# A change to a kernel

A Trainium2 kernel in raw Bass. Each change is traced through the code before it is run; then its result is given, and at the end why.

## The inputs

From the reference program:

~~~python
kernel_name = 'mk_xattn_seq_d2_seqx_r4_999e5a'
~~~

The reference program's inputs, by name, type and shape:

~~~text
x: float32 [1, 2048, 256]
ctx_768: float32 [1, 1601, 192]
L0_xattn_W_proj: float32 [192, 256]
L0_xattn_b_proj: float32 [256]
L0_xattn_g_state: float32 [256]
L0_xattn_beta_state: float32 [256]
L0_xattn_g_input: float32 [256]
L0_xattn_beta_input: float32 [256]
L0_xattn_g_out: float32 [256]
L0_xattn_beta_out: float32 [256]
L0_xattn_W_u: float32 [512, 256]
L0_xattn_b_u: float32 [256]
L0_xattn_W_r: float32 [512, 256]
L0_xattn_b_r: float32 [256]
L0_xattn_W_n: float32 [512, 256]
L0_xattn_b_n: float32 [256]
L1_xattn_ln1_g: float32 [256]
L1_xattn_ln1_b: float32 [256]
L1_xattn_ln2_g: float32 [256]
L1_xattn_ln2_b: float32 [256]
L1_xattn_ln3_g: float32 [256]
L1_xattn_ln3_b: float32 [256]
L1_xattn_sa_wq: float32 [256, 256]
L1_xattn_sa_bq: float32 [256]
L1_xattn_sa_wk: float32 [256, 256]
L1_xattn_sa_bk: float32 [256]
L1_xattn_sa_wv: float32 [256, 256]
L1_xattn_sa_bv: float32 [256]
L1_xattn_sa_wo: float32 [256, 256]
L1_xattn_sa_bo: float32 [256]
L1_xattn_ca_wq: float32 [256, 256]
L1_xattn_ca_bq: float32 [256]
L1_xattn_ca_wk: float32 [256, 192]
L1_xattn_ca_bk: float32 [256]
L1_xattn_ca_wv: float32 [256, 192]
L1_xattn_ca_bv: float32 [256]
L1_xattn_ca_wo: float32 [256, 256]
L1_xattn_ca_bo: float32 [256]
L1_xattn_mlp_w1: float32 [1024, 256]
L1_xattn_mlp_b1: float32 [1024]
L1_xattn_mlp_w2: float32 [256, 1024]
L1_xattn_mlp_b2: float32 [256]
~~~

## The kernel

This version passes the check below. Parts that the changes do not touch are left out, as marked.

~~~python
from contextlib import ExitStack
import numpy as np
import concourse.bass as bass
from concourse import mybir
F32 = mybir.dt.float32
F32R = mybir.dt.float32r
I32 = mybir.dt.int32
ALU = mybir.AluOpType
ACT = mybir.ActivationFunctionType
AX = mybir.AxisListType.X
P = 128
T = 2048
L = 1601
D = 256
CTX = 192
TILES = T // P
CHUNK = 512
CHUNKS = T // CHUNK
TPC = CHUNK // P
LT = -(-L // P)
LLAST = L - (LT - 1) * P
HEADS, HD = 16, 16
# ... lines 23 to 25 left out
HID = 4 * D
# ... lines 27 to 29 left out
NPART = 2
# ... lines 31 to 33 left out
HALF = 64
LPAD = L + 3
CW = CTX + 1
SUM = CTX - P
LAG = 2
RING = 4
# ... lines 40 to 52 left out
ROWS0 = ["L0_xattn_b_u", "L0_xattn_b_n", "L0_xattn_g_out", "L0_xattn_beta_out"]
# ... lines 54 to 72 left out
class Map:
# ... lines 74 to 80 left out
    def put(self, name, shape, dt, off):
        return self.nc.alloc_sbuf_tensor_at(name, shape, dt, offset=off)
    def new(self, name, shape, dt):
        return self.put(name, shape, dt, self.region(int(np.prod(shape[1:])) * 4))
# ... lines 85 to 91 left out
def wait(eng, s, value):
    if not isinstance(value, int) or value > 0:
        eng.wait_ge(s, value)
# ... lines 95 to 100 left out
def build(nc, ctx, d, out):
    def sem(name):
        return ctx.enter_context(nc.semaphore(name))
    m = Map(nc, -(-nc.sbuf_base // 32) * 32, nc.sbuf_usable_end)
# ... lines 105 to 110 stand in the diff
    small = m.new("small", [P, 288], F32)
    flag = m.new("flag", [1, 3], I32)
# ... lines 113 to 121 left out
    oW1 = m.region(2 * HID * 4)
# ... lines 123 to 139 left out
    SQ = s.new("SQ", [P, 2, CHUNK], F32)
    PARTS = s.new("PARTS", [P, 2, NPART, CHUNK], F32)
    R = s.new("R", [HEADS, CHUNK], F32)
    CAWQ = s.new("CAWQ", [P, 2, D], F32)
# ... lines 144 to 149 stand in the diff
    ctxT = s.new("ctxT", [P, 2, LPAD], F32)
    WQ = s.new("WQ", [P, 2, D], F32)
    s = Map(nc, oKST + 2 * T * 4, oV)
    CHI = s.new("CHI", [P, 2, LPAD], F32)
    CLO = s.new("CLO", [P, 2, LPAD], F32)
    CN = s.new("CN", [P, LT, 2 * CW], F32)
    WN = s.new("WN", [P, 2, D + 1], F32)
    QP = [m.put("QP0", [P, 4, CHUNK], F32, oP + 4 * CHUNK * 4), m.put("QP1", [P, 4, CHUNK], F32, oKST)]
    OC = m.put("OC", [P, 2, CHUNK], F32, oKST + 4 * CHUNK * 4)
    assert 6 * CHUNK <= 2 * LPAD
    PH = m.put("PH", [P, RING, CHUNK], F32, oV + T * 8)
    PL = m.put("PL", [P, RING, CHUNK], F32, oV + T * 8 + RING * CHUNK * 4)
    PEXP = m.put("PEXP", [P, RING, CHUNK], F32, oV + T * 8 + RING * CHUNK * 4)
    CAKV = m.put("CAKV", [P, 2, 2, D], F32, oP)
    CABV = m.put("CABV", [P, D], F32, oP + 4 * D * 4)
# ... lines 165 to 171 left out
    CN32 = m.put("CN32", [P, LT, CW], F32, oON)
# ... lines 173 to 180 left out
    PS = ctx.enter_context(nc.psum_tensor("PS", [P, 8, CHUNK], F32))
# ... lines 182 to 187 left out
    def col(name, c=0):
        i = 2 * COLS.index(name) + c
        return cols[:, i:i + 1]
# ... lines 191 to 194 left out
    BRH, NEGM, RS0, STAT, AG, NVAR, NA, NB, NY, NI = 0, 2, 8, 10, 40, 50, 54, 58, 62, 66
    KM, KMT, NCF, QM, QMT, TB, FM, MX = 70, 80, 82, 84, 92, 94, 97, 128
    AGX, NYX, MXP, NMX = 192, 224, 256, 272
    def sm(o, n=1, p=P):
        return small[0:p, o:o + n]
# ... lines 200 to 209 left out
    S = {n: sem(n) for n in names}
    CTX_PARTS = ((0, 2 * CHUNK), (2 * CHUNK, L - 2 * CHUNK))
    s_ctx = [sem(f"ctx_loaded{i}") for i in range(len(CTX_PARTS))]
# ... lines 213 to 222 left out
    NKS = (TILES, LT)
    KEYS = (T, L)
# ... lines 225 to 243 stand in the diff
        ks, qs = ([(kind, n * CHUNK, CHUNK, mm) for mm in range(2)] for kind in "kq")
        norms = [("norm", CHUNKS + 2 * n + i, CHUNK, 0) for i in range(2)]
        stage3.append([(10 * n + i,) + e for i, e in
# ... lines 247 to 261 left out
    def tile_at(k, behind):
        return k - behind if 0 <= k - behind < TILES else None
# ... lines 264 to 270 stand in the diff
        j = k % TPC
        if j == 0 or k // TPC + 1 >= CHUNKS:
# ... lines 273 to 283 stand in the diff
            return KPARTS[:, mm], S[f"k_parts_stored{mm}"], (i - CHUNKS) // 2
        n = i if i < CHUNKS else CHUNKS + (i - CHUNKS) // 2 if i < 3 * CHUNKS else i - CHUNKS
        return PARTS[:, mm], S[f"parts_stored{mm}"], n
    def wait_parts_stored(eng, n, kind=""):
        for mm in range(2):
            eng.wait_ge(S[f"{kind}parts_stored{mm}"], 16 * n)
    def events(a, first):
        NK = NKS[a]
# ... lines 292 to 314 left out
    @block.sync
    def _(sp):
# ... lines 317 to 335 stand in the diff
        sp.dma_start(headsum[:], d["headsum"]).then_inc(S["const_loaded"], 16)
        sp.dma_start(ident[:], d["ident"]).then_inc(S["const_loaded"], 16)
        sp.dma_start(spread[:], d["spread"]).then_inc(S["const_loaded"], 16)
        for i in range(len(ROWS0)):
            sp.dma_start(rows0[:, i, :], d["rows0"][i, :].partition_broadcast(P)).then_inc(S["const_loaded"], 16)
        sp.dma_start(WN[:, 0, :], d["Wr1"][0:P, :]).then_inc(S["w0_loaded"], 16)
        sp.dma_start(WN[0:SUM + 1, 1, :], d["Wr1"][P:CW, :]).then_inc(S["w0_loaded"], 16)
        sp.dma_start(X[:], d["x"].rearrange("(n p) d -> p n d", p=P)).then_inc(S["x_loaded"], 16)
        sp.dma_start(od, d["ones"]).then_inc(S["rows1_loaded"], 16)
        for i in range(len(ROWS1)):
            sp.dma_start(rows1[:, i, :], d["rows1"][i, :].partition_broadcast(P)).then_inc(S["rows1_loaded"], 16)
        for i, n in enumerate(("saq", "sak", "sav")):
            sp.dma_start(SAW[:, i], d[n].rearrange("(c p) n -> p c n", p=P)).then_inc(S["saw_loaded"], 16)
# ... lines 349 to 355 stand in the diff
            for odd in range(2):
                sp.dma_start(stack[odd * HALF + SROW:odd * HALF + NROW, pairs.start * T:pairs.stop * T],
                             od[:, pairs.start * T:pairs.stop * T]).then_inc(s_to, 16)
        def load_keys(g, cols_, s_to):
            for b, part in enumerate(KBLOCK):
                rows = kd[0][part, g * GH * HD:(g + 1) * GH * HD, cols_] \
                    .rearrange("(j two d) n -> two d j n", two=2, d=HD)
                for odd in range(2):
                    at_ = odd * HALF + b * HD
                    sp.dma_start(KST[0][at_:at_ + HD, 2 * g:2 * g + 2, cols_], rows[odd]).then_inc(s_to, 16)
# ... lines 366 to 480 left out
    def _(gp):
        gp.memset(ctxT[:, :, L:LPAD], 0.0).then_inc(S["pads_cleared"], 1)
# ... lines 483 to 489 stand in the diff
            buffer, stored, _ = part_buffer(u if place is None else place)
            gp.wait_ge(S["parts_ready"], u + 1)
            gp.sem_inc(S["pool_stepped"], 1)
            gp.dma_start(dst[:, mm * P:(mm + 1) * P, bass.ds(n, w)].rearrange("r p n -> p r n"),
                         buffer[:, :, 0:w]).then_inc(stored, 16)
        def store_shift(i, a, n):
            gp.wait_ge(S["shift_ready"], i + 1)
            gp.sem_inc(S["pool_stepped"], 1)
            gp.dma_start(sd[a][:, :, bass.ds(n, CHUNK)].rearrange("r h n -> h r n"), Rp[:]) \
                .then_inc(S["shift_stored"], 16)
        gp.wait_ge(S["ctx_taken_dve"], LT)
        gp.dma_start(vd, V[:, 0:LT].rearrange("p k h e -> p (k h e)")).then_inc(S["v_cross_stored"], 16)
# ... lines 502 to 504 left out
        gp.wait_ge(S["w0_loaded"], 80)
        gp.tensor_scalar(W0[:, 2, 0:2, :], W0[:, 2, 0:2, :], 0.5, None, ALU.mult).then_inc(S["w0_halved"], 1)
        for i in range(CHUNKS):
            if i == 1:
                gp.wait_ge(S["l0_pv"], STEPS)
                gp.memset(V[:, TILES // 2:TILES], 1.0).then_inc(S["v_cleared"], 1)
# ... lines 511 to 519 left out
        with gp.Fori(0, CHUNKS - 1) as c:
            for tt in range(TPC):
                gp.wait_ge(A[1]["out_ready"], c * TPC + tt + 1)
                gp.sem_inc(S["pool_stepped"], 1)
                gp.dma_start(out[bass.ds((c * TPC + tt) * P, P), :], XH[:, tt, :]) \
                    .then_inc(S["out_stored"], 16)
# ... lines 526 to 535 stand in the diff
            wait(act, stored, 16 * before)
# ... lines 537 to 543 stand in the diff
            q = QP[b % 2]
            if mm == 0:
                act.activation(q[:, 0, :].bitcast(F32R), PS[:, bank, :], ACT.Identity).then_inc(S["l0_q_hi"], 1)
            else:
                act.activation(q[0:HALF, 3, :].bitcast(F32R), PS[0:HALF, bank, :], ACT.Identity)
                act.activation(q[:, 2, :].bitcast(F32R), PS[:, bank, :], ACT.Identity).then_inc(S["l0_q_hi"], 1)
        def shift_row(b):
# ... lines 551 to 558 stand in the diff
            for c in range(2):
                ins = act.activation(CHI[:, c, n:n + w].bitcast(F32R), ctxT[:, c, n:n + w], ACT.Identity)
            ins.then_inc(S["ctx_hi"], 1)
# ... lines 562 to 578 stand in the diff
            act.wait_ge(S["ln1_T"], i + 1)
            for c in range(2):
# ... lines 581 to 589 left out
        def exps(n):
            kr = key_rows(1, n % LT)
            act.wait_ge(S["l0_scores"], n + 1)
            if n == 0:
                act.wait_ge(S["v_cross_stored"], 16)
            wait(act, S["l0_pv"], n + 1 - RING)
            act.activation(PH[0:kr, n % RING, :].bitcast(F32R), PS[0:kr, n % 2, :], ACT.Exp, scale=SCALE0)
            act.activation(PEXP[0:kr, n % RING, :], PS[0:kr, n % 2, :], ACT.Exp, scale=SCALE0) \
                .then_inc(S["l0_exp"], 1)
# ... lines 599 to 612 left out
        def state_hat(i):
            if i is None:
                return
            if i == 0:
                act.wait_ge(S["x_normed"], 1)
            act.activation(XHS[:, i % 2, 0, :], X[:, i, :], ACT.Identity, scale=sm(NYX + i), bias=sm(NMX + i))
# ... lines 619 to 628 left out
        def slot(k):
# ... lines 630 to 632 left out
            if b >= CHUNKS:
# ... lines 634 to 644 left out
                    candidate(g)
                qkv(LATE.get(k, ()))
# ... lines 647 to 667 stand in the diff
                    state_hat(tile_at(k, 3))
# ... lines 669 to 677 stand in the diff
                    candidate(g)
            if h is not None:
# ... lines 680 to 684 left out
        for a in range(2):
# ... lines 686 to 690 left out
            def chunk(c, first):
                for t in range(steps):
                    kr = key_rows(a, t % NK)
# ... lines 694 to 708 left out
            if a == 1:
# ... lines 710 to 720 left out
                for n in range(2 * units):
# ... lines 722 to 725 left out
                    act.activation(HIDT[:, i, half * END:(half + 1) * END],
                                   PS[:, END_HIDDEN[n % len(END_HIDDEN)], 0:END], ACT.Gelu,
                                   bias=col("L1_xattn_mlp_b1", i)).then_inc(at["unit_taken"], 1)
    @block.tensor
    def _(pe):
# ... lines 731 to 738 stand in the diff
        def take(bank, *released):
            if bank in held:
                pe.wait_ge(*held[bank])
            held[bank] = released
        def q_unit(b, mm):
            if mm == 0:
                pe.wait_ge(S["xt_loaded"], 16 * (b + 2))
            take(q_bank(b, mm), S["l0_q_lo"], 2 * b + mm + 1)
            for c in range(2):
                ins = pe.matmul(PS[:, q_bank(b, mm), :], WQ[:, c, mm * P:(mm + 1) * P], XT[:, c, :],
# ... lines 749 to 760 stand in the diff
            pe.matmul(PS[:, bank, 0:w], q[:, 0, tt * P:(tt + 1) * P].bitcast(F32R),
                      CHI[:, 0, n:n + w].bitcast(F32R), start=True, stop=False)
            pe.matmul(PS[:, bank, 0:w], q[:, 2, tt * P:(tt + 1) * P].bitcast(F32R),
                      CHI[:, 1, n:n + w].bitcast(F32R), start=False, stop=True).then_inc(S["l0_max"], 1)
        def max_rows(b):
            pe.wait_ge(S["l0_negmax"], b + 1)
            take(rows_bank(b), S["l0_shift"], b + 1)
            for tt in range(TPC):
# ... lines 769 to 802 stand in the diff
            for c in range(2):
                ins = pe.transpose(PS[:, 2, c * P:(c + 1) * P], XH1[:, i % 2, c * P:(c + 1) * P], ident[:])
            ins.then_inc(S["ln1_T"], 1)
        def qkv(entries):
            for u, kind, n, w, mm in entries:
                bank = qkv_bank(u)
# ... lines 809 to 822 left out
        def l0_scores(n):
            b, kt = divmod(n, LT)
            kr, q = key_rows(1, kt), QP[b % 2]
            keys = slice(kt * P, kt * P + kr)
            if n == 0:
                pe.wait_ge(S["ctx_lo"], 1)
# ... lines 829 to 832 left out
            out_ = PS[0:kr, n % 2, :]
            pe.matmul(out_, CHI[:, 0, keys].bitcast(F32R), q[:, 0, :].bitcast(F32R), start=True, stop=False)
            pe.matmul(out_, CHI[:, 0, keys].bitcast(F32R), q[:, 1, :].bitcast(F32R), start=False, stop=False)
            pe.matmul(out_, CLO[:, 0, keys].bitcast(F32R), q[:, 0, :].bitcast(F32R), start=False, stop=False)
# ... lines 837 to 846 stand in the diff
                for bank in (4, 5):
                    take(bank, S["l0_oc"], b + 1)
            hi, lo = PH[0:kr, n % RING, :].bitcast(F32R), PL[0:kr, n % RING, :].bitcast(F32R)
# ... lines 850 to 855 left out
        def route(i):
# ... lines 857 to 862 stand in the diff
            pe.matmul(PS[:, 6, 0:D + 1], OC[0:SUM + 1, 1, tt * P:(tt + 1) * P], WN[0:SUM + 1, 1, :],
# ... lines 864 to 871 left out
        def gates(i):
            pe.wait_ge(S["l0_concat"], i + 1)
            wait(pe, S["l0_candz"], i)
# ... lines 875 to 973 left out
        for a in range(2):
# ... lines 975 to 984 left out
            def general(f):
# ... lines 986 to 988 left out
                def one(c):
                    for g in range(GROUPS):
                        pe.wait_ge(G[f]["q"], 16 * QLOADS * (c * GROUPS + g + 1))
                        for j in range(GH):
                            for tt in range(TPC):
                                if g or j or tt:
                                    pe.wait_ge(G[f]["max"], (c * GROUPS + g) * GH * TPC + j * TPC + tt)
                                lo, pair = (j % 2) * HALF, 2 * g + j // 2
# ... lines 997 to 1026 left out
            def scores(c, n, first):
                h = c * steps * 2 + n
                t, half = n // 2, n % 2
                g, kt = t // NK, t % NK
                kr = key_rows(a, kt)
# ... lines 1032 to 1044 left out
                for jj in range(2):
                    lo = jj * HALF
# ... lines 1047 to 1050 left out
            def pv(c, t):
                g, kt = t // NK, t % NK
                kr = key_rows(a, kt)
# ... lines 1054 to 1077 left out
            def piece(kind, i, q, part, at=at):
                first, last = part == 0, part == PARTS_OF[kind] - 1
                def share(n):
                    w = n // PARTS_OF[kind]
                    return range(part * w, (part + 1) * w)
                if kind == "y":
                    if i == 0 and first:
                        pe.wait_ge(at["normed"], (q + 1) * GP)
                        pe.wait_ge(at["wop"], 16)
                    for g in share(GP):
                        ins = pe.matmul(PS[:, 7, 0:D], ONF[:, g, i * P:(i + 1) * P], WOP[:, g, :],
                                        start=(g == 0), stop=(g == GP - 1))
                    if last:
                        ins.then_inc(at["y"], 1)
                if kind == "h":
                    pe.wait_ge(at["hat"], q + 1)
                    for tt in range(TPC):
                        ins = pe.transpose(PS[:, 7, tt * P:(tt + 1) * P],
                                           XH[:, tt, i * P:(i + 1) * P], ident[:])
                    ins.then_inc(at["hT"], 1)
                if kind in ("u", "m"):
                    if first:
                        pe.wait_ge(at["hc"], 2 * q + 2)
                    for c in share(2):
                        ins = pe.matmul(PS[:, 7, :], (CAWQ if kind == "u" else W1)[:, c, i * P:(i + 1) * P],
                                        HC[:, c, :], start=(c == 0), stop=(c == 1))
                    if last:
                        ins.then_inc(at["unit"], 1)
                if kind == "n":
                    norm(3 * CHUNKS + q, CHUNK, 7, share(2))
                if kind == "o":
                    if first:
                        pe.wait_ge(at["gelu"], q + 1)
                    for k in share(HID // P):
                        ins = pe.matmul(PS[:, 7, 0:D], HIDT[:, k, i * P:(i + 1) * P], W2[:, k, :],
                                        start=(k == 0), stop=(k == HID // P - 1))
                    if last:
                        ins.then_inc(at["mlp"], 1)
# ... lines 1116 to 1199 left out
    def _(ve):
# ... lines 1201 to 1219 left out
        def two(dst, src, link):
            link(ve.tensor_copy(dst[0].bitcast(F32R), src))
            return ve.tensor_tensor(dst[1].bitcast(F32R), src, dst[0], ALU.subtract)
# ... lines 1223 to 1229 stand in the diff
            ve.wait_ge(S["parts_ready"], u + 1)
        def lower_parts(u, w, mm):
            ve.wait_ge(S["squares"], u + 1)
            hi, lo = (part_buffer(u)[0][:, r, 0:w] for r in range(NPART))
            ve.tensor_tensor(lo.bitcast(F32R), lo, hi, ALU.subtract).then_inc(S["parts_ready"], 1)
            ve.wait_ge(S["parts_ready"], u + 1)
        def k_norm(i, a, n, w, bank=6):
            ve.wait_ge(S["norms"], i + 1)
            ve.tensor_reduce(sm(KM + 4 * a + n, 1, HEADS), PS[0:HEADS, bank, 0:w], AX, ALU.max) \
                .then_inc(S["norms_taken"], 1)
            ve.wait_ge(S["norms_taken"], i + 1)
            if n == CHUNKS - 1:
                ch(ve.tensor_reduce(sm(KMT + a, 1, HEADS), sm(KM + 4 * a, 4, HEADS), AX, ALU.max))
                ch(ve.tensor_scalar(sm(NCF + a, 1, HEADS), sm(KMT + a, 1, HEADS), -1.0 / (2 * AMGM), None,
                                    ALU.mult))
# ... lines 1245 to 1248 left out
        def q_norm(i, n, bank):
# ... lines 1250 to 1252 left out
            ve.tensor_reduce(small[0:HEADS, bass.ds(QM + n, 1)], PS[0:HEADS, bank, :], AX, ALU.max) \
                .then_inc(S["norms_taken"], 1)
            ve.wait_ge(S["norms_taken"], i + 1)
            shift_rows(CHUNKS + n)
        def v_features(n, kr):
            return V[0:kr, n, :, :].rearrange("p (b r) (q e) -> p b (r q) e", r=2, e=HD)[:, :, 0:4:3, :]
        def q_lo(b, mm):
            ve.wait_ge(S["l0_q_hi"], 2 * b + mm + 1)
            bank, q = q_bank(b, mm), QP[b % 2]
            if mm == 0:
                ins = ve.tensor_tensor(q[:, 1, :].bitcast(F32R), PS[:, bank, :], q[:, 0, :], ALU.subtract)
            else:
                ins = ve.tensor_tensor(q[HALF:P, 2, :].bitcast(F32R), PS[HALF:P, bank, :], q[HALF:P, 2, :],
# ... lines 1266 to 1311 stand in the diff
            for i in tiles:
                ins = ve.bn_stats(sm(96 + 6 * i, 6), X[:, i, :])
            ch(ins)
            if tiles.stop < TILES:
                return
            for i in range(TILES):
                ins = ve.bn_aggr(sm(AGX + 2 * i, 2), sm(96 + 6 * i, 6))
            ch(ins)
            rsqrt(TILES, ch, ag=AGX, y=sm(NYX, TILES), tmp=(128, 144, 160, 176))
            mean = sm(AGX, 2 * TILES).rearrange("p (n two) -> p n two", two=2)[:, :, 0:1].rearrange("p n o -> p (n o)")
            ve.scalar_tensor_tensor(out=sm(NMX, TILES), in0=mean, scalar=-1.0, in1=sm(NYX, TILES),
                                    op0=ALU.mult, op1=ALU.mult).then_inc(S["x_normed"], 1)
# ... lines 1324 to 1327 left out
        def qkv(entries):
            for u, kind, n, w, mm in entries:
# ... lines 1330 to 1334 left out
                elif kind == "norm":
# ... lines 1336 to 1338 left out
                    ve.tensor_reduce(sm(QM + c, 1, HEADS), PS[0:HEADS, qkv_bank(u), :], AX, ALU.max) \
                        .then_inc(S["norms_taken"], 1)
                    ve.wait_ge(S["norms_taken"], n + 1)
                elif kind == "v":
# ... lines 1343 to 1346 left out
                    if n == TILES // 2:
                        ve.wait_ge(S["v_cleared"], 2)
                    ve.tensor_tensor(v_features(n, P),
                                     PS[:, qkv_bank(u), 0:D].rearrange("p (b r e) -> p b r e", r=2, e=HD),
                                     row("L1_xattn_sa_bv").rearrange("p (b r e) -> p b r e", r=2, e=HD),
                                     ALU.add).then_inc(S["v_unit_taken"], 1)
                else:
                    lower_parts(SQK + 4 * (n // CHUNK) + 2 * "kq".index(kind) + mm, w, mm)
        def lower(n):
            kr = key_rows(1, n % LT)
            ve.wait_ge(S["l0_exp"], n + 1)
            ve.tensor_tensor(PL[0:kr, n % RING, :].bitcast(F32R), PEXP[0:kr, n % RING, :], PH[0:kr, n % RING, :],
                             ALU.subtract).then_inc(S["l0_lo"], 1)
        def norms(r, f, h):
# ... lines 1361 to 1409 left out
        def slot(k):
# ... lines 1411 to 1421 left out
            if j == 0:
                more = b + 1 < CHUNKS
# ... lines 1424 to 1438 stand in the diff
            ms = max_share(k)
            def maxima(i):
# ... lines 1441 to 1443 left out
                    negmax(b + 1)
            lower(n)
# ... lines 1446 to 1455 stand in the diff
            lower(n + 2)
            if j < TPC - 1:
# ... lines 1458 to 1465 stand in the diff
                qkv(stage3[DENSE[k]])
        for a in range(2):
            NK, at = NKS[a], A[a]
            def decide(f):
                _, c0, n = DECIDES[f]
                _, column_ready, made = decision(f)
                ve.wait_ge(S["norms_taken"], (3 + a) * CHUNKS if f != 1 else 4 * CHUNKS - 1)
# ... lines 1473 to 1548 left out
            def piece(kind, i, q, a=a, at=at):
                if kind in "yo":
                    xt = X[:, bass.ds(q * TPC + i, 1), :].rearrange("p o d -> p (o d)")
                if kind == "y":
                    ve.wait_ge(at["y"], q * TPC + i + 1)
                    ve.tensor_tensor(XH[:, i, :], PS[:, 7, 0:D], row(("L1_xattn_sa_bo", "L1_xattn_ca_bo")[a]),
                                     ALU.add).then_inc(at["y_taken"], 1)
                    ve.wait_ge(at["y_taken"], q * TPC + i + 1)
                    ch(ve.tensor_tensor(xt, XH[:, i, :], xt, ALU.add))
                    stats(xt, i, ch)
                if kind == "h":
                    ln = ("L1_xattn_ln2_", "L1_xattn_ln3_")[a]
                    ve.wait_ge(at["hT"], 2 * q + i + 1)
                    ve.tensor_scalar(HC[:, i, :], PS[:, 7, :], col(ln + "g", i), col(ln + "b", i),
                                     ALU.mult, ALU.add).then_inc(at["hc"], 1)
                    ve.wait_ge(at["hc"], 2 * q + i + 1)
                if kind == "u":
                    ve.wait_ge(at["unit"], 2 * q + i + 1)
                    wait(ve, S[f"parts_stored{i}"], 16 * (CQ // 2 + q - CHUNKS))
                    ve.tensor_scalar(PARTS[:, i, 1, :], PS[:, 7, :], col("L1_xattn_ca_bq", i), None, ALU.add) \
                        .then_inc(at["unit_taken"], 1)
                    ve.wait_ge(at["unit_taken"], 2 * q + i + 1)
                    parts(CQ // 2 + q, CHUNK, i)
                if kind == "n":
                    q_norm(3 * CHUNKS + q, q, 7)
                if kind == "m":
                    ve.wait_ge(at["unit"], HID // P * q + i + 1)
                    ve.tensor_scalar(HIDT[:, i, :], PS[:, 7, :], col("L1_xattn_mlp_b1", i), None, ALU.add) \
                        .then_inc(at["unit_taken"], 1)
                    ve.wait_ge(at["unit_taken"], HID // P * q + i + 1)
                if kind == "o":
                    ve.wait_ge(at["mlp"], q * TPC + i + 1)
                    ve.tensor_tensor(XH[:, i, :], PS[:, 7, 0:D], row("L1_xattn_mlp_b2"), ALU.add) \
                        .then_inc(at["mlp_taken"], 1)
                    ve.wait_ge(at["mlp_taken"], q * TPC + i + 1)
                    ve.tensor_tensor(XH[:, i, :], XH[:, i, :], xt, ALU.add).then_inc(at["out_ready"], 1)
                    ve.wait_ge(at["out_ready"], q * TPC + i + 1)
# ... lines 1586 to 1656 left out
def kernel(**inputs):
# ... lines 1658 to 1681 left out
    headsum = _np.zeros((P, 2, HEADS), _np.float32)
    spread = _np.zeros((P, P), _np.float32)
    for p in range(P):
        for half in range(2):
# ... lines 1686 to 1688 left out
    data.update(headsum=headsum, spread=spread, ident=_np.eye(P, dtype=_np.float32), ones=ones)
# ... lines 1690 to 1699 left out
~~~

## The check

Each version is built for the chip and then run in the instruction-level simulator with its race detector on. The run must end, and the outputs must be finite and agree with the reference within bounds. A version can fail by a data race, a semaphore race, a deadlock, NaN or inf, wrong values, a read of memory that it has not written, or a refusal by the build. The simulator fills memory that was never written with NaN and refuses most reads of bytes that still belong to an earlier tile.

## Change 1, to the kernel above

~~~diff
--- before.py
+++ after.py
@@ -105,6 +105,7 @@
     ident = m.new("ident", [P, P], F32)
     spread = m.new("spread", [P, P], F32)
     headsum = m.new("headsum", [P, 2, HEADS], F32)
+    headR = m.new("headR", [P, 2, HEADS], F32)
     cols = m.new("cols", [P, NCOL + 2], F32)
     rows1 = m.new("rows1", [P, len(ROWS1), D], F32)
     X = m.new("X", [P, TILES, D], F32)
@@ -144,6 +145,7 @@
     NQ = m.put("NQ", [P, CHUNK], F32, oQST + 7 * CHUNK * 4)
     KPARTS = m.put("KPARTS", [P, 2, NPART, CHUNK], F32, oW1)
     ONES = m.put("ONES", [P, LPAD], F32, oW1)
+    KA = m.put("KA", [P, 3, D], F32, oW1)
     hF = m.put("hF", [P, 2, 2 * CHUNK], F32, oP)
     SAW = m.put("SAW", [P, 3, 2, D], F32, oXH)
     s = Map(nc, oKST, oV)
@@ -225,19 +227,19 @@
     def key_rows(a, kt):
         return min(P, KEYS[a] - kt * P)
     CK, SQK, CQ = 0, 2 * CHUNKS, 6 * CHUNKS
-    def numbered(entries):
-        out, u = [], 0
-        for e in entries:
-            out.append((None if e[0] in ("norm", "max") else u,) + e)
-            u += e[0] not in ("norm", "max")
-        return out
     pcs = pieces(L)
-    stage1 = [("v", kt, 0, 0) for kt in range(LT)]
-    for i, (n, w) in enumerate(pcs):
-        stage1 += [("k", n, w, mm) for mm in range(2)]
-        stage1 += [("max", i * len(pcs) + p, 0, 0) for p in range(len(pcs))]
-        stage1 += [("norm", i, w, 0)]
-    stage1 = numbered(stage1)
+    MAXES = TPC * len(pcs)
+    FIRST_MAX = [(tt, p) for half in range(2) for tt in range(TPC) for p in (2 * half, 2 * half + 1)]
+    START = [("v", n) for n in range(6)]
+    for n in range(6, LT):
+        START += [("max", 2 * (n - 6)), ("max", 2 * (n - 6) + 1), ("v", n)]
+    START += [("max", n) for n in range(2 * (LT - 6), MAXES)]
+    CONTEXT_KEYS = {1: [("k", 0)], 2: [("k", 1)], 4: [("norm", 0), ("k", 2)], 5: [("k", 3)],
+                    7: [("norm", 1), ("k", 4)], 8: [("k", 5)], 10: [("norm", 2), ("k", 6)], 11: [("k", 7)],
+                    12: [("norm", 3)]}
+    CONTEXT_ORDER = [e for n in sorted(CONTEXT_KEYS) for e in CONTEXT_KEYS[n]]
+    def context_bank(e):
+        return 6 + CONTEXT_ORDER.index(e) % 2
     stage3, taken3, done3 = [], [], []
     for n in range(CHUNKS):
         vs = [("v", kt, 0, 0) for kt in range(n * TPC, (n + 1) * TPC)]
@@ -264,7 +266,9 @@
     def q_bank(b, mm):
         return 2 + mm if b else 4 + mm
     def max_bank(m):
-        return 2 + m % 2 if m >= TPC * len(pcs) else (4, 5, 7)[m % 3]
+        return 2 + m % 2 if m >= MAXES else (4, 5, 7)[m % 3]
+    def max_tile(m):
+        return FIRST_MAX[m] if m < MAXES else divmod(m % MAXES, len(pcs))
     def rows_bank(b):
         return 2 if b else 4
     def max_share(k):
@@ -273,11 +277,6 @@
             return []
         first = (k // TPC + 1) * TPC * len(pcs)
         return [first + m for m in ((0, 1, 2, 3, 4, 5), (6, 7, 8, 9, 10, 11), (12, 13, 14, 15))[j - 1]]
-    def taken(u):
-        kinds = [e[1] for e in stage1 if e[0] is not None]
-        if kinds[u] == "k":
-            return S["squares"], kinds[:u + 1].count("k")
-        return S["ctx_taken_dve"], kinds[:u + 1].count("v")
     def part_buffer(u):
         i, mm = u // 2, u % 2
         if CHUNKS <= i < 3 * CHUNKS and (i - CHUNKS) % 2 == 0:
@@ -317,19 +316,23 @@
         def load_xt(b):
             sp.dma_start(XT[:], d["xT"].rearrange("(c p) t -> p c t", p=P)[:, :, b * CHUNK:(b + 1) * CHUNK]) \
                 .then_inc(S["xt_loaded"], 16)
-        sp.dma_start(WQ[:], d["Wq"].rearrange("(c p) n -> p c n", p=P)).then_inc(S["xt_loaded"], 16)
-        load_xt(0)
-        for i, (n, w) in enumerate(CTX_PARTS):
+        def load_context(i):
+            n, w = CTX_PARTS[i]
             sp.dma_start(ctxT[:, 0, n:n + w], d["ctxT"][0:P, n:n + w]).then_inc(s_ctx[i], 16)
             for half in range(2):
                 sp.dma_start(ctxT[half * HALF:(half + 1) * HALF, 1, n:n + w], d["ctxT"][P:CTX, n:n + w]) \
                     .then_inc(s_ctx[i], 16)
-            if i == 0:
-                for j, name in ((1, "cav"), (0, "cak")):
-                    sp.dma_start(CAKV[:, j, 0], d[name][0:P, :]).then_inc(S["cakv_loaded"], 16)
-                    sp.dma_start(CAKV[0:HALF, j, 1], d[name][P:CTX, :]).then_inc(S["cakv_loaded"], 16)
-                sp.dma_start(CABV[:], d["cabv"].partition_broadcast(P)).then_inc(S["cakv_loaded"], 16)
-                sp.dma_start(cols[:], d["cols"]).then_inc(S["cols_loaded"], 16)
+        sp.dma_start(WQ[:], d["Wq"].rearrange("(c p) n -> p c n", p=P)).then_inc(S["xt_loaded"], 16)
+        load_xt(0)
+        load_context(0)
+        sp.dma_start(CAKV[:, 1, 0], d["cav"][0:P, :]).then_inc(S["cakv_loaded"], 16)
+        sp.dma_start(CAKV[0:HALF, 1, 1], d["cav"][P:CTX, :]).then_inc(S["cakv_loaded"], 16)
+        sp.dma_start(CABV[:], d["cabv"].partition_broadcast(P)).then_inc(S["cakv_loaded"], 16)
+        load_context(1)
+        sp.dma_start(CAKV[:, 0, 0], d["cak"][0:P, :]).then_inc(S["cols_loaded"], 16)
+        for half in range(2):
+            sp.dma_start(CAKV[half * HALF:(half + 1) * HALF, 0, 1], d["cak"][P:CTX, :]).then_inc(S["cols_loaded"], 16)
+        sp.dma_start(cols[:], d["cols"]).then_inc(S["cols_loaded"], 16)
         sp.dma_start(CN32[:, 0:LT - 1, :], d["ctx1"][0:(LT - 1) * P, :].rearrange("(k p) n -> p k n", p=P)) \
             .then_inc(S["cn_loaded"], 16)
         sp.dma_start(CN32[0:LLAST, LT - 1, :], d["ctx1"][(LT - 1) * P:L, :]).then_inc(S["cn_loaded"], 16)
@@ -349,7 +352,7 @@
         sp.dma_start(CAWQ[:], d["caq"].rearrange("(c p) n -> p c n", p=P)).then_inc(S["saw_loaded"], 16)
         sp.wait_ge(S["l0_q"], 2)
         load_xt(1)
-        sp.wait_ge(S["ctx_lo"], 1)
+        sp.wait_ge(S["ctx_lo"], 2)
         for i, n in enumerate(("Wu", "Wr", "Wn")):
             sp.dma_start(W0[:, i], d[n].rearrange("(c p) n -> p c n", p=P)).then_inc(S["w0_loaded"], 16)
         def load_ones(pairs, s_to):
@@ -483,7 +486,7 @@
         gp.wait_ge(S["pads_cleared"], 1)
         gp.memset(ONES[SUM:SUM + 1, :], 1.0).then_inc(S["pads_cleared"], 1)
         gp.wait_ge(S["pads_cleared"], 2)
-        gp.memset(CAKV[HALF:P, :, 1, :], 0.0).then_inc(S["pads_cleared"], 1)
+        gp.memset(CAKV[HALF:P, 1, 1, :], 0.0).then_inc(S["pads_cleared"], 1)
         gp.wait_ge(S["pads_cleared"], 3)
         gp.memset(V[:], 1.0).then_inc(S["v_cleared"], 1)
         def store_parts(u, dst, n, w, mm, place=None):
@@ -526,10 +529,6 @@
         gp.wait_ge(S["out_stored"], 16 * (TILES - TPC))
     @block.scalar
     def _(act):
-        act.wait_ge(S["cols_loaded"], 16)
-        for c in range(2):
-            act.mul(sm(BRH + c), col("L0_xattn_b_r", c), 0.5).then_inc(S["half_bias"], 1)
-        act.wait_ge(S["half_bias"], 2)
         def split(u, bank, w, mm, bias):
             wait(act, S["parts_ready"], u - 1)
             buffer, stored, before = part_buffer(u)
@@ -537,7 +536,7 @@
             wait(act, S["norms"], u // 2)
             act.activation(buffer[:, 1, 0:w], PS[:, bank, 0:w], ACT.Identity, bias=bias)
             act.activation(buffer[:, 0, 0:w].bitcast(F32R), PS[:, bank, 0:w], ACT.Identity, bias=bias)
-            act.activation(SQ[:, mm, 0:w], PS[:, bank, 0:w], ACT.Square, bias=bias).then_inc(S["squares"], 1)
+            act.activation(SQ[:, mm, 0:w].bitcast(F32R), PS[:, bank, 0:w], ACT.Square, bias=bias).then_inc(S["squares"], 1)
         def q_hi(b, mm):
             act.wait_ge(S["l0_q"], 2 * b + mm + 1)
             bank = q_bank(b, mm)
@@ -551,8 +550,7 @@
             act.wait_ge(S["l0_rows"], b + 1)
             act.activation(QP[b % 2][SUM:SUM + 1, 3, :].bitcast(F32R), PS[SUM:SUM + 1, rows_bank(b), :],
                            ACT.Identity).then_inc(S["l0_shift"], 1)
-        act.wait_ge(S["pads_cleared"], 2)
-        act.activation(CLO[SUM:SUM + 1, 1, :].bitcast(F32R), ONES[SUM:SUM + 1, :], ACT.Identity)
+        act.wait_ge(S["pads_cleared"], 1)
         for i, (n, w) in enumerate(CTX_PARTS):
             act.wait_ge(s_ctx[i], 48)
             w += (LPAD - L) * (i == 1)
@@ -562,17 +560,27 @@
             if i == 0:
                 for mm in range(2):
                     q_hi(0, mm)
+        act.wait_ge(S["pads_cleared"], 2)
+        act.activation(CLO[SUM:SUM + 1, 1, :].bitcast(F32R), ONES[SUM:SUM + 1, :], ACT.Identity) \
+            .then_inc(S["half_bias"], 1)
         act.wait_ge(S["cn_loaded"], 32)
         act.activation(CN[:, 0:LT - 1, 0:CW].bitcast(F32R), CN32[:, 0:LT - 1, :], ACT.Identity)
         act.activation(CN[0:LLAST, LT - 1, 0:CW].bitcast(F32R), CN32[0:LLAST, LT - 1, :], ACT.Identity) \
             .then_inc(S["ctx_hi"], 1)
-        split_unit = CK
-        for u, kind, n, w, mm in stage1:
-            if kind == "k":
-                act.wait_ge(S["ctx_unit"], u + 1)
-                split(split_unit, u % 4, w, mm, col("L1_xattn_ca_bk", mm))
-                split_unit += 1
+        act.wait_ge(S["cols_loaded"], 64)
+        act.wait_ge(S["half_bias"], 1)
+        for c in range(2):
+            ins = act.activation(KA[:, 2 * c, :].bitcast(F32R), CAKV[:, 0, c, :], ACT.Identity)
+        ins.then_inc(S["ctx_hi"], 1)
+        for c in range(2):
+            act.mul(sm(BRH + c), col("L0_xattn_b_r", c), 0.5).then_inc(S["half_bias"], 1)
+        act.wait_ge(S["half_bias"], 3)
         shift_row(0)
+        def context_keys(n):
+            for e in CONTEXT_KEYS.get(n, ()):
+                if e[0] == "k":
+                    act.wait_ge(S["ctx_unit"], LT + e[1] + 1)
+                    split(CK + e[1], context_bank(e), pcs[e[1] // 2][1], e[1] % 2, col("L1_xattn_ca_bk", e[1] % 2))
         def h_taken(i):
             if i >= 2 * TPC:
                 act.wait_ge(S["qkv_unit"], done3[10 * (i // TPC - 2) + 9])
@@ -647,21 +655,24 @@
                 if h is not None:
                     h_taken(h)
                 return
-            exps(n)
+            def piece(n):
+                exps(n)
+                context_keys(n)
+            piece(n)
             if j == 0 and b + 1 < CHUNKS:
                 q_hi(b + 1, 0)
-            exps(n + 1)
+            piece(n + 1)
             if j == 0 and b:
                 routed_out(b - 1)
             if g is not None:
                 reset(g)
             if j == 0 and b + 1 < CHUNKS:
                 q_hi(b + 1, 1)
-            exps(n + 2)
+            piece(n + 2)
             if g is not None:
                 update(g)
             if j == 0:
-                exps(n + 3)
+                piece(n + 3)
                 if g is not None:
                     candidate(g)
                 if k >= TPC - 1:
@@ -669,9 +680,9 @@
                 if r is not None:
                     concat(r)
             else:
-                state_hat(tile_at(k, 3))
                 if j == TPC - 1 and b + 1 < CHUNKS:
                     shift_row(b + 1)
+                state_hat(tile_at(k, 3))
                 if r is not None:
                     concat(r)
                 if g is not None:
@@ -731,8 +742,8 @@
         def norm(i, w, bank, halves=range(2)):
             pe.wait_ge(S["squares"], 2 * (i + 1))
             for mm in halves:
-                ins = pe.matmul(PS[0:HEADS, bank, 0:w], headsum[:, mm, :], SQ[:, mm, 0:w],
-                                start=(mm == 0), stop=(mm == 1))
+                ins = pe.matmul(PS[0:HEADS, bank, 0:w + w % 2], headR[:, mm, :].bitcast(F32R),
+                                SQ[:, mm, 0:w + w % 2].bitcast(F32R), start=(mm == 0), stop=(mm == 1))
             if 1 in halves:
                 ins.then_inc(S["norms"], 1)
         held = {}
@@ -749,12 +760,12 @@
                                 start=(c == 0), stop=(c == 1))
             ins.then_inc(S["l0_q"], 1)
         def max_piece(m):
-            b, tt, p = m // (TPC * len(pcs)), m // len(pcs) % TPC, m % len(pcs)
+            b, (tt, p) = m // MAXES, max_tile(m)
             n, w = pcs[p]
             w += w % 2
-            if m == 0:
-                pe.wait_ge(S["ctx_hi"], len(CTX_PARTS))
-            if m % (TPC * len(pcs)) == 0:
+            if b == 0:
+                pe.wait_ge(S["ctx_hi"], 1 + p // 2)
+            if m % MAXES == 0:
                 pe.wait_ge(S["l0_q_lo"], 2 * b + 2)
             bank, q = max_bank(m), QP[b % 2]
             take(bank, S["l0_max_taken"], m + 1)
@@ -769,34 +780,45 @@
                 ins = pe.matmul(PS[SUM:SUM + 1, rows_bank(b), tt * P:(tt + 1) * P], sm(NEGM + tt), ident[:],
                                 start=True, stop=True)
             ins.then_inc(S["l0_rows"], 1)
+        def context_value(kt):
+            if kt == 0:
+                pe.wait_ge(S["cakv_loaded"], 48)
+                pe.wait_ge(S["pads_cleared"], 3)
+            if kt * P % (2 * CHUNK) == 0:
+                pe.wait_ge(s_ctx[kt * P // (2 * CHUNK)], 48)
+            take(kt % 4, S["ctx_taken_dve"], kt + 1)
+            kr = key_rows(1, kt)
+            for c in range(2):
+                ins = pe.matmul(PS[0:kr, kt % 4, 0:D], ctxT[:, c, kt * P:kt * P + kr], CAKV[:, 1, c, :],
+                                start=(c == 0), stop=(c == 1))
+            ins.then_inc(S["ctx_unit"], 1)
         for mm in range(2):
             q_unit(0, mm)
-        pe.wait_ge(S["cakv_loaded"], 80)
-        pe.wait_ge(S["pads_cleared"], 3)
-        for u, kind, n, w, mm in stage1:
+        for kind, n in START:
             if kind == "max":
                 max_piece(n)
-                continue
-            if kind == "norm":
-                if n == 0:
-                    pe.wait_ge(S["const_loaded"], 16 * (3 + len(ROWS0)))
-                wait(pe, S["norms_taken"], n)
-                norm(n, w, 6)
-                continue
-            if kind == "v" and n * P % (2 * CHUNK) == 0:
-                pe.wait_ge(s_ctx[n * P // (2 * CHUNK)], 48)
-            take(u % 4, *taken(u))
-            for c in range(2):
-                if kind == "k":
-                    ins = pe.matmul(PS[:, u % 4, 0:w], CAKV[:, 0, c, mm * P:(mm + 1) * P], ctxT[:, c, n:n + w],
-                                    start=(c == 0), stop=(c == 1))
-                else:
-                    kr = key_rows(1, n)
-                    ins = pe.matmul(PS[0:kr, u % 4, 0:D], ctxT[:, c, n * P:n * P + kr], CAKV[:, 1, c, :],
-                                    start=(c == 0), stop=(c == 1))
-            ins.then_inc(S["ctx_unit"], 1)
-        pe.wait_ge(S["norms_taken"], CHUNKS)
+            else:
+                context_value(n)
+        pe.wait_ge(S["const_loaded"], 16 * (3 + len(ROWS0)))
         max_rows(0)
+        def context_keys(n):
+            for e in CONTEXT_KEYS.get(n, ()):
+                bank, i = context_bank(e), e[1]
+                if e[0] == "norm":
+                    take(bank, S["norms_taken"], i + 1)
+                    norm(i, pcs[i][1], bank)
+                    continue
+                take(bank, S["squares"], i + 1)
+                if i == 0:
+                    pe.wait_ge(S["ctx_lo"], 3)
+                (n_, w), mm = pcs[i // 2], slice(i % 2 * P, (i % 2 + 1) * P)
+                out_, keys = PS[:, bank, 0:w + w % 2], slice(n_, n_ + w + w % 2)
+                pe.matmul(out_, KA[:, 0, mm].bitcast(F32R), CHI[:, 0, keys].bitcast(F32R), start=True, stop=False)
+                pe.matmul(out_, KA[:, 1, mm].bitcast(F32R), CHI[:, 0, keys].bitcast(F32R), start=False, stop=False)
+                pe.matmul(out_, KA[:, 0, mm].bitcast(F32R), CLO[:, 0, keys].bitcast(F32R), start=False, stop=False)
+                pe.matmul(out_, KA[:, 2, mm].bitcast(F32R), CHI[:, 1, keys].bitcast(F32R), start=False, stop=False)
+                pe.matmul(out_, KA[0:HALF, 2, mm].bitcast(F32R), CLO[0:HALF, 1, keys].bitcast(F32R),
+                          start=False, stop=True).then_inc(S["ctx_unit"], 1)
         def h_transposed(i):
             pe.wait_ge(S["ln1_hat"], i + 1)
             take(2, S["ln1_taken"], i + 1)
@@ -837,10 +859,13 @@
             pe.matmul(out_, CHI[:, 1, keys].bitcast(F32R), q[:, 2, :].bitcast(F32R), start=False, stop=False)
             pe.matmul(out_, CLO[0:SUM + 1, 1, keys].bitcast(F32R), q[0:SUM + 1, 3, :].bitcast(F32R),
                       start=False, stop=True).then_inc(S["l0_scores"], 1)
+            context_keys(n)
         def l0_pv(n):
             if n < 0:
                 return
             b, kt = divmod(n, LT)
+            if n == 0:
+                pe.wait_ge(S["ctx_lo"], 2)
             kr, first, last = key_rows(1, kt), kt == 0, kt == LT - 1
             pe.wait_ge(S["l0_lo"], n + 1)
             if first:
@@ -857,6 +882,7 @@
             b, tt = divmod(i, TPC)
             if i == 0:
                 pe.wait_ge(S["w0_loaded"], 80)
+                pe.wait_ge(S["norms_taken"], CHUNKS)
             pe.wait_ge(S["l0_oc"], b + 1)
             wait(pe, S["l0_hat"], i)
             pe.matmul(PS[:, 6, 0:D + 1], OC[:, 0, tt * P:(tt + 1) * P], WN[:, 0, :], start=True, stop=False)
@@ -1223,7 +1249,7 @@
         def parts(i, w, mm):
             u = 2 * i + mm
             hi, lo = (PARTS[:, mm, r, 0:w] for r in range(NPART))
-            ve.tensor_tensor(SQ[:, mm, 0:w], lo, lo, ALU.mult).then_inc(S["squares"], 1)
+            ve.tensor_tensor(SQ[:, mm, 0:w].bitcast(F32R), lo, lo, ALU.mult).then_inc(S["squares"], 1)
             ve.wait_ge(S["squares"], u + 1)
             ch(ve.tensor_copy(hi.bitcast(F32R), lo))
             ve.tensor_tensor(lo.bitcast(F32R), lo, hi, ALU.subtract).then_inc(S["parts_ready"], 1)
@@ -1266,46 +1292,51 @@
                                        ALU.subtract)
             ins.then_inc(S["l0_q_lo"], 1)
         def max_taken(m):
-            p = m % len(pcs)
+            b, (tt, p) = m // MAXES, max_tile(m)
             ve.wait_ge(S["l0_max"], m + 1)
-            ve.tensor_reduce(sm(MXP + m % (TPC * len(pcs))), PS[:, max_bank(m), 0:pcs[p][1]], AX, ALU.max) \
+            ve.tensor_reduce(sm(MXP + tt * len(pcs) + p), PS[:, max_bank(m), 0:pcs[p][1]], AX, ALU.max) \
                 .then_inc(S["l0_max_taken"], 1)
         def negmax(b):
             ve.wait_ge(S["l0_max_taken"], (b + 1) * TPC * len(pcs))
             ve.tensor_reduce(sm(NEGM, TPC), sm(MXP, TPC * len(pcs)).rearrange("p (t n) -> p t n", t=TPC), AX, ALU.max,
                              negate=True).then_inc(S["l0_negmax"], 1)
-        ve.wait_ge(S["const_loaded"], 16 * (3 + len(ROWS0)))
-        ve.wait_ge(S["cakv_loaded"], 80)
-        for mm in range(2):
-            q_lo(0, mm)
-        split_unit = CK
-        for u, kind, n, w, mm in stage1:
-            if kind == "norm":
-                k_norm(n, 1, n, w)
+        for kind, n in START:
             if kind == "max":
                 max_taken(n)
-            if kind == "k":
-                if n == 0 and mm == 0:
-                    ve.wait_ge(S["ctx_hi"], len(CTX_PARTS))
-                    ve.tensor_tensor(CLO[:, 0, 0:L].bitcast(F32R), ctxT[:, 0, 0:L], CHI[:, 0, 0:L], ALU.subtract)
-                    ve.tensor_tensor(CLO[0:SUM, 1, 0:L].bitcast(F32R), ctxT[0:SUM, 1, 0:L], CHI[0:SUM, 1, 0:L],
-                                     ALU.subtract)
-                    ve.wait_ge(S["ctx_hi"], len(CTX_PARTS) + 1)
-                    ve.tensor_tensor(CN[:, 0:LT - 1, CW:2 * CW].bitcast(F32R), CN32[:, 0:LT - 1, :],
-                                     CN[:, 0:LT - 1, 0:CW], ALU.subtract)
-                    ve.tensor_tensor(CN[0:LLAST, LT - 1, CW:2 * CW].bitcast(F32R), CN32[0:LLAST, LT - 1, :],
-                                     CN[0:LLAST, LT - 1, 0:CW], ALU.subtract).then_inc(S["ctx_lo"], 1)
-                lower_parts(split_unit, w, mm)
-                split_unit += 1
-            if kind == "v":
-                ve.wait_ge(S["ctx_unit"], u + 1)
-                kr = key_rows(1, n)
-                if n == 0:
-                    ve.wait_ge(S["v_cleared"], 1)
-                ve.tensor_tensor(v_features(n, kr), PS[0:kr, u % 4, 0:D].rearrange("p (b r e) -> p b r e", r=2, e=HD),
-                                 CABV[0:kr].rearrange("p (b r e) -> p b r e", r=2, e=HD),
-                                 ALU.add).then_inc(S["ctx_taken_dve"], 1)
+                continue
+            if n == 4:
+                for mm in range(2):
+                    q_lo(0, mm)
+            ve.wait_ge(S["ctx_unit"], n + 1)
+            kr = key_rows(1, n)
+            if n == 0:
+                ve.wait_ge(S["v_cleared"], 1)
+            ve.tensor_tensor(v_features(n, kr), PS[0:kr, n % 4, 0:D].rearrange("p (b r e) -> p b r e", r=2, e=HD),
+                             CABV[0:kr].rearrange("p (b r e) -> p b r e", r=2, e=HD),
+                             ALU.add).then_inc(S["ctx_taken_dve"], 1)
         negmax(0)
+        ve.wait_ge(S["ctx_hi"], len(CTX_PARTS))
+        ve.tensor_tensor(CLO[:, 0, :].bitcast(F32R), ctxT[:, 0, :], CHI[:, 0, :], ALU.subtract)
+        ve.tensor_tensor(CLO[0:SUM, 1, :].bitcast(F32R), ctxT[0:SUM, 1, :], CHI[0:SUM, 1, :], ALU.subtract) \
+            .then_inc(S["ctx_lo"], 1)
+        ve.wait_ge(S["ctx_hi"], len(CTX_PARTS) + 1)
+        ve.tensor_tensor(CN[:, 0:LT - 1, CW:2 * CW].bitcast(F32R), CN32[:, 0:LT - 1, :],
+                         CN[:, 0:LT - 1, 0:CW], ALU.subtract)
+        ve.tensor_tensor(CN[0:LLAST, LT - 1, CW:2 * CW].bitcast(F32R), CN32[0:LLAST, LT - 1, :],
+                         CN[0:LLAST, LT - 1, 0:CW], ALU.subtract).then_inc(S["ctx_lo"], 1)
+        ve.wait_ge(S["const_loaded"], 16 * (3 + len(ROWS0)))
+        ve.tensor_copy(headR[:].bitcast(F32R), headsum[:])
+        ve.wait_ge(S["ctx_hi"], len(CTX_PARTS) + 2)
+        ve.tensor_tensor(KA[:, 1, :].bitcast(F32R), CAKV[:, 0, 0, :], KA[:, 0, :], ALU.subtract)
+        ve.tensor_tensor(KA[HALF:P, 2, :].bitcast(F32R), CAKV[HALF:P, 0, 1, :], KA[HALF:P, 2, :],
+                         ALU.subtract).then_inc(S["ctx_lo"], 1)
+        def context_keys(n):
+            for e in CONTEXT_KEYS.get(n, ()):
+                i = e[1]
+                if e[0] == "norm":
+                    k_norm(i, 1, i, pcs[i][1], context_bank(e))
+                else:
+                    lower_parts(CK + i, pcs[i // 2][1], i % 2)
         def x_stats(tiles):
             if tiles.start == 0:
                 ve.wait_ge(S["x_loaded"], 16)
@@ -1424,15 +1455,19 @@
                 lower(n)
                 if more:
                     q_lo(b + 1, 0)
+                context_keys(n)
                 lower(n + 1)
                 gates(g)
                 if more:
                     q_lo(b + 1, 1)
+                context_keys(n + 1)
                 lower(n + 2)
+                context_keys(n + 2)
                 norms(r, f, h)
                 finish(f)
                 candidate(g)
                 lower(n + 3)
+                context_keys(n + 3)
                 if k == 0:
                     x_stats(range(0, 6))
                 return
@@ -1446,10 +1481,12 @@
             maxima(0)
             norms(r, f, h)
             maxima(1)
+            context_keys(n)
             maxima(2)
             lower(n + 1)
             gates(g)
             maxima(3)
+            context_keys(n + 1)
             if j == TPC - 1:
                 maxima(4)
             finish(f)
@@ -1458,8 +1495,9 @@
                 maxima(4)
             candidate(g)
             maxima(5)
-            if k < TPC:
-                x_stats((None, range(6, 10), range(10, 14), range(14, 16))[k])
+            context_keys(n + 2)
+            if k < TPC - 1:
+                x_stats((None, range(6, 12), range(12, 16))[k])
         for k in range(SLOTS):
             slot(k)
             if k in DENSE:
~~~

### Trace

1. Inventory in diff order.
- `headR` (128 bytes per partition) is new. `KA` [P,3,256] is new at `oW1`, beside `ONES` and `KPARTS`.
- `stage1`, `numbered` and `taken` go. `START`, `FIRST_MAX`, `CONTEXT_KEYS` and `context_bank` (banks 6 and 7) come in.
- sync: `cakv_loaded` totals 48, `cols_loaded` totals 64, and the W0 load waits `ctx_lo` 2.
- gpsimd: the CAKV pad memset shrinks to index 1.
- scalar: the opening bias work moves, SQ is written as F32R, `half_bias` reaches 3, `ctx_hi` reaches 4, and splits go behind `exps`.
- tensor: `norm` is F32R, `context_value` is new, and the K projection moves into `l0_scores`.
- vector: START loop, `ctx_lo` in three increments, `context_keys`, wider CLO, new `x_stats` ranges.

2. START by hand. v0..v5 come first. n=6..12 then each emit two max entries and a v, giving max 0..13 and 13 v entries; `range(14, 16)` adds the rest, 16 in all. v uses banks 0..3 and `take` makes v4 wait `ctx_taken_dve` 1. max 0 takes bank 4, held by `l0_q_lo` 1. Vector runs `q_lo` before v4, needing `l0_q_hi` 2, which scalar gives after CHI part 0. Tensor can issue v0..v3 and both `q_unit` without vector's q_lo, so there is no cycle. Vector consumes in the same list order.

3. Do the early maxima read CHI too soon? `FIRST_MAX` gives p 0,1 for four tiles, then p 2,3, with `ctx_hi` 1 and 2. `pieces` is left out; four pieces follow from the 16 maxima, and with width 512 p=1 ends at 1024, exactly CHI part 0. Shorter equal pieces also fit. The maximum is stored at `tt * len(pcs) + p`, which `negmax` reads as (t, n). Good.

4. Loads. Tensor waits `cakv_loaded` 48: cav twice and CABV, three DMAs. `pads_cleared` 3 covers CAKV[64:128,1,1]. Vector reads CABV after `ctx_unit`, hence after that wait. `cols_loaded` 64 is cak, its two halves, and cols: four DMAs. The Trainium skill's DMA page says only the full count means the data landed, and each of these waits asks the full total.

5. KA over ONES. `gp.memset(ONES...)` writes row 64; scalar reads it in the CLO row copy, which raises `half_bias` to 1. Scalar then waits `half_bias` 1 before writing KA[:,0] and KA[:,2]. Vector writes KA[:,1] and KA[64:128,2] after `ctx_hi` 4 (two parts, CN, KA). Tensor waits `ctx_lo` 3 at unit 0. KPARTS is first used at `i >= CHUNKS`, behind stage 3 projections issued after KA's last read at n=11. No overlap in the printed lines.

6. Is the product right? KA[:,2] holds hi in rows 0..63 and lo in rows 64..127, and CHI[:,1] holds the context's last 64 features twice, so that matmul gives hi·hi + lo·hi. The last one gives KA hi × CLO rows 0..63, excluding the ones row at 64. The first three cover features 0..127. One start, one stop. CLO is now written over all 1604 columns, from ctxT pads zeroed before `pads_cleared` 1 and CHI part 1 widened by 3, so column 1601 is valid.

7. CLO row 64 is now written after `ctx_hi` 2, so `ctx_lo` 1 no longer covers it. Who orders it before scores(0)? It precedes `shift_row(0)` on scalar, with `half_bias` 1 waited upon. Scores(0) also reads the QP row that shift_row writes; the `l0_shift` wait probably stands in the left-out lines 829 to 832, and that same increment covers the CLO row.

8. headR. Vector's copy follows `const_loaded` 112 and precedes the instruction raising `ctx_lo` to 3 on the same vector queue, with another vector wait between. Tensor has waited `ctx_lo` 3 before norm 0. SQ writers, `split` and `parts`, both bitcast to F32R.

9. Norm reads `w + w % 2` columns of SQ while split writes w. With w=65, column 65 is read. Pieces 0..2 wrote 512 columns, so it is old but written, and the reduce stops at `0:w`. If the first piece were odd this would be unwritten, but `pieces` is left out.

10. ctxT shares `oKST` with QP1 and OC. Scalar writes QP1 after exps(0), which needs scores(0), which needs `ctx_lo` 1, after vector's last ctxT read; tensor's value matmuls precede scores. The K projection no longer reads ctxT.

11. Banks 6/7. The order gives k0:6, k1:7, norm0:6, k2:7, k3:6, norm1:7, k4:6, k5:7, norm2:6, k6:7, k7:6, norm3:7. k1 waits `l0_max_taken` 15 (m=14 held bank 7). k3 waits `norms_taken` 1. Route (bank 6) starts behind `norms_taken` 4, which also covers norm3. Scores banks 0 and 1 are freed because `max_rows(0)` waits negmax, after every v was taken.

12. Deadlock, first trips. Scalar after exps(1) waits `ctx_unit` 14; tensor issues k0 after scores(1). Norm0 at n=4 needs `squares` 2, from the split after exps(2). split(2) waits `norms` 1, issued before k2 in the same call. Middle: k3 at n=5 needs vector's k_norm 0, behind `maxima(0)` and `maxima(1)` of that slot. That closes only if tensor issues max pieces 0 and 1 of the slot before scores(5); those tensor slot lines are left out, so this stays a residual risk. Last: norm3 at n=12 needs `squares` 8, from the split after exps(11), already available.

13. PARTS reuse: split(u) needs `parts_stored`, from gpsimd. Its left-out stores come near the V store, before the W0 halving. Delay of `w0_halved` is harmless as gates come after slot 4. PARTS cannot alias XT, since the earlier splits were already unordered with `load_xt(1)`.

14. `ctx_lo` 2 gates the W0 load after CN32 and ctxT reads, and pv(0) waits it for CN. `x_stats` covers 0..6, 6..12, 12..16 in slots 0 to 2; state_hat first runs at k=3. `half_bias` ends at 3 with its own wait. Space grows by 128 bytes; the total cannot be formed.

15. Weighing: no printed line gives a fault. The riskiest new access is tensor's KA read over the old ONES bytes, closed by `pe.wait_ge(S["ctx_lo"], 3)` and scalar's `half_bias` 1. The remaining doubts are the left-out tensor slot order and `pieces`. The forecast is a pass.

Verdict before the run: it passes the check (chance of passing: 80 in 100).

### Result

The version passed the check. It also gave the right result on a Trainium2 chip.

## Why change 1 passed

A near version failed with a data race:

~~~text
RaceCondition: Single-core race (core 0)
WRITE(KA_80) without proper synchronization with prior op READ(ONES_79) which is Activation instruction #8, but this WRITE is only synchronized with Activation instructions through #0.
Prior Instruction I-1164 : ACT Activation wait:S[pads_cleared]>=2 out=[dt.float32r@CLO_86_set+206916:[[3208, 1], [1, 1604]]] in=[dt.float32@ONES_79_set+102656:[[1604, 1], [1, 1604]], 0, 1, 0] func=ActivationFunctionType.Identity 
Current Instruction I-1169 : ACT Activation wait:S[cols_loaded]>=64 out=[dt.float32r@KA_80_set:[[768, 128], [1, 256]]] in=[dt.float32@CAKV_95_set:[[1024, 128], [1, 256]], 0, 1, 0] func=ActivationFunctionType.Identity 
~~~

From that version to this one (the hunks that bear on the fault; 4 others are left out):

~~~diff
--- before.py
+++ after.py
@@ -562,5 +562,6 @@
                     q_hi(0, mm)
         act.wait_ge(S["pads_cleared"], 2)
-        act.activation(CLO[SUM:SUM + 1, 1, :].bitcast(F32R), ONES[SUM:SUM + 1, :], ACT.Identity)
+        act.activation(CLO[SUM:SUM + 1, 1, :].bitcast(F32R), ONES[SUM:SUM + 1, :], ACT.Identity) \
+            .then_inc(S["half_bias"], 1)
         act.wait_ge(S["cn_loaded"], 32)
         act.activation(CN[:, 0:LT - 1, 0:CW].bitcast(F32R), CN32[:, 0:LT - 1, :], ACT.Identity)
@@ -568,4 +569,5 @@
             .then_inc(S["ctx_hi"], 1)
         act.wait_ge(S["cols_loaded"], 64)
+        act.wait_ge(S["half_bias"], 1)
         for c in range(2):
             ins = act.activation(KA[:, 2 * c, :].bitcast(F32R), CAKV[:, 0, c, :], ACT.Identity)
@@ -573,5 +575,5 @@
         for c in range(2):
             act.mul(sm(BRH + c), col("L0_xattn_b_r", c), 0.5).then_inc(S["half_bias"], 1)
-        act.wait_ge(S["half_bias"], 2)
+        act.wait_ge(S["half_bias"], 3)
         shift_row(0)
         def context_keys(n):
~~~

The place most likely to break is `KA`, put at `oW1` over `ONES`. Scalar reads `ONES[SUM:SUM + 1, :]` into the `CLO` row, then on the same engine writes `KA[:, 2 * c, :]`. `KA` takes 3072 bytes per partition and `ONES` 6416 from the same offset, and the read row is partition 64, inside the write.

In this version the `CLO` activation raises `half_bias`, and `act.wait_ge(S["half_bias"], 1)` stands before the `KA` writes. No other `half_bias` increment comes earlier, so value 1 can only mean that the read is complete. The later wait rises to 3 for the two bias multiplies.

The near version had neither the increment nor that wait. Its message names exactly this pair: I-1164 reads `ONES_79`, I-1169 writes `KA_80`, and the write is "only synchronized with Activation instructions through #0" while the read is #8. The rule comes from the message: issue order on one engine does not order one Activation instruction's write after an earlier Activation instruction's read of the same bytes; a waited increment does. Four other hunks between the two versions are not printed; the message names only the `ONES` read and the `KA` write.

The trace in hindsight. The forecast was right. Step 5 decided it: it follows the `ONES` read, the `half_bias` increment to 1 and the wait before `KA`, the pair in the near version's message. Recounted and holding: 16 maxima and 13 values, `cakv_loaded` 48, `cols_loaded` 64, `const_loaded` 112, `ctx_hi` 4, the order of banks 6 and 7, `ctx_unit` 14, `squares` 8. Step 3 and step 9 rest on the left-out `pieces`, step 7 on left-out waits before the first scores. Step 12 leaves the tensor slot order open, and step 13 guesses the gpsimd stores and reasons about `PARTS` and `XT` from the earlier version. The run settles these for the checker, and the right result on the chip fits them.

To carry over. When a new buffer is placed over one that the same engine reads earlier, look for an increment on that read, or on a later compute instruction of that engine, and a wait for it before the first write. Check that no other increment can meet the wait.
